# A change to a kernel

A Trainium2 kernel in raw Bass. Each change is traced through the code before it is run; then its result is given, and at the end why.

## The inputs

From the reference program:

~~~python
kernel_name = 'mk_gnn_preln_d4_gnn_r32_743ca8'
~~~

The reference program's inputs, by name, type and shape:

~~~text
x: float32 [625, 512]
src: int32 [20000]
dst: int32 [20000]
edge_type_10: int32 [20000]
edge_weight: float32 [20000]
node_vec1: float32 [625, 1]
L0_gnn_W1: float32 [512, 512]
L0_gnn_b1: float32 [512]
L0_gnn_W2: float32 [512, 512]
L0_gnn_b2: float32 [512]
L1_gnn_W1: float32 [512, 64]
L1_gnn_b1: float32 [64]
L1_gnn_W2: float32 [64, 512]
L1_gnn_b2: float32 [512]
L2_gnn_f_w1: float32 [64, 16]
L2_gnn_f_b1: float32 [16]
L2_gnn_f_w2: float32 [16, 16]
L2_gnn_f_b2: float32 [16]
L2_gnn_s1_w: float32 [4, 16, 512]
L2_gnn_s1_b: float32 [4, 512]
L2_gnn_b1_w: float32 [4, 16, 512]
L2_gnn_b1_b: float32 [4, 512]
L2_gnn_wq: float32 [4, 512, 512]
L2_gnn_bq: float32 [4, 512]
L2_gnn_wk: float32 [4, 512, 512]
L2_gnn_bk: float32 [4, 512]
L2_gnn_wv: float32 [4, 512, 512]
L2_gnn_bv: float32 [4, 512]
L2_gnn_wo: float32 [4, 512, 512]
L2_gnn_bo: float32 [4, 512]
L2_gnn_s2_w: float32 [4, 16, 512]
L2_gnn_s2_b: float32 [4, 512]
L2_gnn_b2_w: float32 [4, 16, 512]
L2_gnn_b2_b: float32 [4, 512]
L2_gnn_m_w1: float32 [4, 512, 512]
L2_gnn_m_b1: float32 [4, 512]
L2_gnn_m_w2: float32 [4, 512, 512]
L2_gnn_m_b2: float32 [4, 512]
L3_gnn_Wq: float32 [2, 512, 512]
L3_gnn_bq: float32 [2, 512]
L3_gnn_Wk: float32 [2, 512, 512]
L3_gnn_bk: float32 [2, 512]
L3_gnn_Wv: float32 [2, 512, 512]
L3_gnn_bv: float32 [2, 512]
L3_gnn_Ws: float32 [2, 512, 512]
L3_gnn_bs: float32 [2, 512]
L3_gnn_W1: float32 [512, 1024]
L3_gnn_b1: float32 [1024]
L3_gnn_W2: float32 [1024, 512]
L3_gnn_b2: float32 [512]
L3_gnn_ln_g: float32 [512]
L3_gnn_ln_b: float32 [512]
~~~

## The kernel

This version passes the check below. Parts that the changes do not touch are left out, as marked.

~~~python
from contextlib import ExitStack
import concourse.bass as bass
import numpy as np
from concourse import mybir
FP32, F32R = mybir.dt.float32, mybir.dt.float32r
BF16, FP16, I32 = mybir.dt.bfloat16, mybir.dt.float16, mybir.dt.int32
ALU = mybir.AluOpType
ACT = mybir.ActivationFunctionType
N, D, E = 625, 512, 20000
TILES, R = 5, 125
C = D // 128
H2 = 314
W = 2 * H2
SLOTS = 4
# ... lines 15 to 17 left out
BLOCKS, HEADS2 = 4, 4
LAYERS, HEADS3 = 2, 8
SCALE2, SCALE3 = float(np.sqrt(D // HEADS2)), float(np.sqrt(D // HEADS3))
# ... lines 21 to 24 left out
COND = 16
ET = E // R
CHUNKS = 5
CT = ET // CHUNKS
PACK = 4096.0
ROUND = 1.5 * 2 ** 23
class Jobs:
    def __init__(self, ring, names, times=1):
        self.filled, self.drained, counts = ring
        self.at = {n: (i % SLOTS, i // SLOTS) for i, n in enumerate(names)}
        assert len(self.at) == len(names)
        self.before = list(counts)
        self.uses = [sum(i % SLOTS == s for i in range(len(names))) for s in range(SLOTS)]
        counts[:] = [b + times * n for b, n in zip(counts, self.uses)]
    def count(self, name, it):
        s, k = self.at[name]
        return it * self.uses[s] + (self.before[s] + k)
    def wait_filled(self, eng, name, it=0):
        s = self.at[name][0]
        eng.wait_ge(self.filled[s], self.count(name, it) + 1)
        return s
    def wait_drained(self, eng, name, it=0):
        eng.wait_ge(self.drained[self.at[name][0]], self.count(name, it) + 1)
    def acquire(self, eng, name, it=0):
        n = self.count(name, it)
        if not isinstance(n, int) or n > 0:
            eng.wait_ge(self.drained[self.at[name][0]], n)
        return self.at[name][0]
class Steps:
    def __init__(self, sem, per_body=0):
        self.sem, self.per_body, self.n, self.it = sem, per_body, 0, 0
    def body(self, it):
        assert isinstance(it, int) and it == 0 or self.n in (0, self.per_body), (self.sem, self.n)
        self.it, self.n = it, 0
    def done(self, ins):
        ins.then_inc(self.sem, 1)
# ... lines 61 to 67 left out
def attention_jobs(heads, spot1, spot2):
    names = []
    for h in range(heads):
        for t in range(TILES):
            names.append(f"s{h}_{t}")
            u = h * TILES + t - LAG
            if u >= 0:
                names.append(f"t{u // TILES}_{u % TILES}")
            if u >= 0 and u % TILES == TILES - 1:
                names += spot1(h)
                names.append(f"pv{u // TILES}")
            if t == TILES - 2:
                names += spot2(h)
    for u in range(heads * TILES - LAG, heads * TILES):
        names.append(f"t{u // TILES}_{u % TILES}")
    return names + [f"pv{heads - 1}"]
def build(nc, a, out):
    sizes = dict(res=10240, mask=12576, w0=16384, w1=16384, w2=16384, yt=20480, qk=20096, v=20480,
                 p=12576, pt=25120, ot=20096, ws=8192, cond=2528, rows=6144, small=4096)
    origin, at = (nc.sbuf_base + 31) // 32 * 32, {}
    for name, size in sizes.items():
        at[name] = origin
        origin += size
    assert origin <= nc.sbuf_usable_end, (origin, nc.sbuf_usable_end)
    def sb(name, region, shape, dtype=FP32, skip=0):
        return nc.alloc_sbuf_tensor_at(name, shape, dtype, offset=at[region] + skip, align_bytes=16)
# ... lines 94 to 102 left out
    ps = [nc.alloc_psum_tensor(f"ps{s}", [128, 1024], FP32) for s in range(SLOTS)]
    def wide(s, p0=0, p1=128):
        return ps[s][p0:p1, :].rearrange("p (a b) -> p a b", a=2)[:, :, 0:H2]
    def blocks(s, n, p=128):
        return ps[s][0:p, 0:128 * n].rearrange("p (a b) -> p a b", a=n)[:, :, 0:R]
# ... lines 108 to 121 left out
    denom = small("denom", [R, SMALL_RING])
    rinv = small("rinv", [R, SMALL_RING])
    b0c = small("b0c", [128, C])
    bq2 = small("bq2", [128, BLOCKS * C])
    bk2 = small("bk2", [128, BLOCKS * C])
    bm2 = small("bm2", [128, BLOCKS * C])
    bq3 = small("bq3", [128, LAYERS * C])
    bk3 = small("bk3", [128, LAYERS * C])
    bs3 = small("bs3", [128, LAYERS * C])
    b1c3 = small("b1c3", [128, 2 * C])
    xn = sb("xn", "p", [R, 2, D])
    y1 = sb("y1", "p", [R, D], skip=2 * D * 4)
    y2 = sb("y2", "p", [R, 2, D], skip=3 * D * 4)
    vtmp = sb("vtmp", "ot", [R, 2, D])
    ftmp = sb("ftmp", "p", [128, 2, W])
    prob = sb("prob", "p", [R, RING_P, W])
    yt = pair("yt", "yt", [128, C, W])
    q = [pair(f"q{n}", "qk", [128, W], 2 * n * W * 4) for n in range(2)]
    k = [pair(f"k{n}", "qk", [128, W], (4 + 2 * n) * W * 4) for n in range(2)]
    v = pair("v", "v", [R, TILES, D])
    ht = pair("ht", "v", [128, C, W])
    pt = pair("pt", "pt", [R, TILES, W])
    ot = pair("ot", "ot", [128, C, W])
    rows = [sb(f"row{n}", "rows", [R, D], FP32, n * D * 4) for n in range(3)]
    cond = sb("cond", "cond", [128, W], F32R)
    ws_raw = sb("ws_raw", "ws", [128, 2, D])
    ws = sb("ws", "ws", [128, 2, D], F32R, 2 * D * 4)
    def sem(name):
        return nc.alloc_semaphore(name)
    def row(ap):
        return ap.rearrange("(a n) -> a n", a=1).to_broadcast([R, D])
# ... lines 153 to 173 stand in the diff
            ins = pe.transpose(ps[s][0:rows_out, 128 * b:128 * b + rows_in], source(b),
                               ident[0:rows_in, 0:rows_in])
        ins.then_inc(jobs.filled[s], 1)
    def t_slice(t):
        return slice(t * R, (t + 1) * R)
    def proj(weights, act):
        return (lambda c: (lambda i, kk: weights[i][:, kk, c * 128:(c + 1) * 128])), (lambda j, kk: act[j][:, kk, :])
    def split_weights(pool, steps, slot, split_sem, pieces=range(C), cols=D):
        for kk in pieces:
            own(pool)
            steps.done(pool.tensor_scalar(w[slot][0][:, kk, 0:cols], w_raw[slot][:, kk, 0:cols], 1.0, 1.0,
                                          ALU.mult, ALU.mult))
            steps.wait(pool)
            pool.tensor_tensor(w[slot][1][:, kk, 0:cols], w_raw[slot][:, kk, 0:cols],
                               w[slot][0][:, kk, 0:cols].bitcast(FP32), ALU.subtract).then_inc(split_sem, 1)
    def dve_stats(dve, steps, t, source, stats_done):
        steps.done(dve.bn_stats(stats[:, t, :], source))
        steps.wait(dve)
        own(dve)
        dve.bn_aggr(mv[:, t, :], stats[:, t, :]).then_inc(stats_done, 1)
    def pool_rstd(pool, steps, t, rstd_done):
        own(pool)
        steps.done(pool.tensor_scalar(rstd[:, t:t + 1], mv[:, t, 1:2], EPS, 1.0, ALU.add, ALU.mult))
        steps.wait(pool)
        steps.done(pool.tensor_tensor(rstd[:, t:t + 1], rstd[:, t:t + 1], neg_half[:, :], ALU.pow))
        steps.wait(pool)
        own(pool)
        pool.tensor_scalar(nmr[:, t:t + 1], mv[:, t, 0:1], rstd[:, t:t + 1], -1.0, ALU.mult,
                           ALU.mult).then_inc(rstd_done, 1)
    def act_hi(act, jobs, name, it, out_ap, in_ap, hi_done, bias=0.0):
        jobs.wait_filled(act, name, it)
        act.activation(out_ap, in_ap, ACT.Identity, bias=bias).then_inc(hi_done, 1)
    def pe_scores(pe, jobs, h, t, it, qs, ks, r0, r1):
        pe_wide(pe, jobs, f"s{h}_{t}", it, lambda i, kk: qs[i][r0:r1, t_slice(t)], lambda j, kk: ks[j][r0:r1, :], 1, R)
    def pe_prob_transposes(pe, jobs, u, it, units, scaled):
        pe.wait_ge(scaled, it * units + u + 1)
# ... lines 210 to 218 stand in the diff
        o = u % SMALL_RING
        own(dve)
        dve.tensor_tensor_reduce(out=halves(prob[:, u % RING_P, :]), in0=wide(s, 0, R),
                                 in1=halves(mask[:, u % TILES, :]), scale=-scale, scalar=1e20, op0=ALU.add,
                                 op1=ALU.min, accum_out=low[:, o:o + 1]).then_inc(jobs.drained[s], 1)
    def act_exp(act, jobs, u, it, exp_done):
        jobs.wait_drained(act, f"s{u // TILES}_{u % TILES}", it)
        o = u % SMALL_RING
        act.activation(prob[:, u % RING_P, :], prob[:, u % RING_P, :], ACT.Exp, bias=low[:, o:o + 1], scale=-1.0,
                       accum_out=denom[:, o:o + 1]).then_inc(exp_done, 1)
    def dve_inverse(dve, steps, u, it, units, exp_done, rinv_done):
        dve.wait_ge(exp_done, it * units + u + 1)
        o = u % SMALL_RING
        steps.done(dve.tensor_scalar(rinv[:, o:o + 1], denom[:, o:o + 1], 1e-16, None, ALU.add))
        steps.wait(dve)
        dve.reciprocal(rinv[:, o:o + 1], rinv[:, o:o + 1]).then_inc(rinv_done, 1)
    def pool_scale(pool, u, it, units, rinv_done, scaled):
        pool.wait_ge(rinv_done, it * units + u + 1)
        o = u % SMALL_RING
        own(pool)
        pool.tensor_scalar(prob[:, u % RING_P, :], prob[:, u % RING_P, :], rinv[:, o:o + 1], 1.0, ALU.mult,
                           ALU.mult).then_inc(scaled, 1)
    def pt_view(part, t):
        return pt[part][:, :, t_slice(t)]
    cnt = sb("cnt", "p", [R, TILES, W])
    ids = [sb(n, "rows", [R, ET], I32, skip) for n, skip in (("dst_i", 0), ("src_i", 640))]
    dstf = sb("dstf", "rows", [R, ET], FP32, 1280)
    srcf = sb("srcf", "rows", [R, ET], FP32, 1920)
    srcm = sb("srcm", "rows", [R, ET], FP32, 2560)
    srcv = sb("srcv", "rows", [R, ET], FP32, 3200)
    upper = sb("upper", "rows", [R, ET], FP32, 3840)
    node = sb("node", "qk", [R, W], FP16)
    OH = 4
    oh_d = sb("oh_d", "qk", [R, OH, W], BF16, 1280)
    oh_s = sb("oh_s", "qk", [R, OH, H2], BF16, 1280 + OH * W * 2)
    above = sb("above", "ws", [R, 2, H2])
    below = sb("below", "ws", [R, 2, H2], FP32, 2 * H2 * 4)
    quotient = sb("quotient", "cond", [R, H2])
    h_pair = pair("h", "yt", [R, TILES, D])
    def bank(n, cols=H2):
        return ps[n // 2][0:R, 512 * (n % 2):512 * (n % 2) + cols]
# ... lines 260 to 270 left out
    with nc.Block() as block:
        @block.sync
        def _(sp):
# ... lines 274 to 286 left out
        def _(pool):
# ... lines 288 to 300 left out
            def add(c):
                for m in range(TILES):
# ... lines 303 to 305 left out
                    pool.tensor_tensor(cnt[:, m, 0:H2], cnt[:, m, 0:H2], below[:, n % 2, :],
                                       ALU.add).then_inc(s_added, 1)
                    pool.tensor_tensor(cnt[:, m, H2:W], cnt[:, m, H2:W], above[:, n % 2, :],
# ... lines 309 to 319 left out
        def _(dve):
# ... lines 321 to 325 left out
            steps.done(dve.tensor_scalar(upper[:], srcf[:], float(H2), None, ALU.is_ge))
            steps.wait(dve)
            dve.tensor_scalar(srcv[:], upper[:], PACK - 1, 1.0, ALU.mult, ALU.add).then_inc(s_idf, 1)
            dve.scalar_tensor_tensor(out=srcm[:], in0=upper[:], scalar=-float(H2), in1=srcf[:], op0=ALU.mult,
# ... lines 330 to 332 left out
            def onehots(tile, o, first):
# ... lines 334 to 337 left out
                dve.tensor_scalar(oh_s[:, o, :], node[:, 0:H2], srcm[:, bass.ds(tile, 1)],
# ... lines 339 to 372 left out
        def _(act):
# ... lines 374 to 381 left out
        def _(pe):
            def edge_tile(c, tile, o, start, stop):
                pe.wait_ge(s_oh, 2 * tile + 2)
                for m in range(TILES):
                    ins = pe.matmul(bank((c * TILES + m) % 8), oh_d[:, o, t_slice(m)], oh_s[:, o, :], start=start,
                                    stop=stop)
                ins.then_inc(s_ohu, 1)
                return ins
            for c in range(CHUNKS):
# ... lines 391 to 397 left out
                for o in range(OH):
                    ins = edge_tile(c, c * CT + CT - OH + o, o, False, o == OH - 1)
                pe.wait_ge(s_ohu, (c + 1) * CT)
                pe.sem_inc(s_cf, 1)
    bi = pair("bi", "pt", [R, TILES, W])
# ... lines 403 to 405 left out
    def ai(part, t):
        return ai_hi[:, t, :] if part == 0 else ai_lo[:, t, :] if t < 3 else ai_lo2[:, t - 3, :]
# ... lines 408 to 412 left out
    r_sum = sb("r_sum", "pt", [R, TILES, HID], FP32, 8 * W * 4)
# ... lines 414 to 422 left out
    noise = sb("noise", "pt", [64, W])
    phase = sb("phase", "pt", [64, W], FP32, W * 4)
    turns = sb("turns", "pt", [64, W], I32, 2 * W * 4)
    angle = sb("angle", "pt", [64, W], FP32, 3 * W * 4)
    emb = sb("emb", "pt", [64, W], FP32, 4 * W * 4)
    pre = sb("pre", "pt", [COND, W], FP32, 5 * W * 4)
    sig = sb("sig", "pt", [COND, W], FP32, 6 * W * 4)
    cond_hi = sb("cond_hi", "pt", [128, W], F32R, 7 * W * 4)
    CONST = 8 * W * 4 + TILES * HID * 4
    act1 = sb("act1", "pt", [32, W], FP32, CONST)
    f_w1 = sb("f_w1", "pt", [64, COND], FP32, CONST + W * 4)
    f_w2 = sb("f_w2", "pt", [COND + 1, 128], FP32, CONST + W * 4 + 64)
    f_b1 = sb("f_b1", "pt", [COND, 1], FP32, CONST + W * 4 + 592)
    freq = sb("freq", "pt", [64, 1], FP32, CONST + W * 4 + 624)
    quarter = sb("quarter", "pt", [64, 1], FP32, CONST + W * 4 + 656)
    shift = sb("shift", "pt", [64, 1], FP32, CONST + W * 4 + 688)
# ... lines 439 to 441 left out
    tail = ["o0", "o1", "c1", "o2", "o3", "y0", "o4", "y1", "r", "y2", "y3", "y4", "c2", "ga"]
# ... lines 443 to 445 left out
    jobs = Jobs(ring, names)
    s_hi, s_ai, s_relu, s_fd = sem("g_hi"), sem("g_ai_split"), sem("g_relu"), sem("g_f_split")
# ... lines 448 to 471 left out
    def split_ws(pool, steps):
        own(pool)
# ... lines 474 to 482 left out
    with nc.Block() as block:
        @block.sync
        def _(sp):
# ... lines 486 to 521 left out
        def _(pool):
# ... lines 523 to 528 left out
            pool.memset(bi[0][:, :, N:W].bitcast(FP32), 0.0).then_inc(s_pad, 1)
            pool.memset(bi[1][:, :, N:W].bitcast(FP32), 0.0).then_inc(s_pad, 1)
# ... lines 531 to 548 left out
            for count, tile, value in ((1, f_w2, 0.0), (2, act1, 1.0)):
                pool.memset(tile[:], value).then_inc(s_k, 1)
                pool.wait_ge(s_k, count)
            for quad in range(2):
                part = slice(32 * quad, 32 * quad + 32)
                steps.done(pool.iota(freq[part, :], [[0, 1]], base=1, channel_multiplier=1,
                                     allow_small_or_imprecise_dtypes=True))
                steps.done(pool.memset(quarter[part, :], 0.25 * quad))
                steps.done(pool.memset(shift[part, :], float(np.pi / 2) * quad))
# ... lines 558 to 573 left out
            for part in yt:
                steps.done(pool.memset(part[:, :, N:W].bitcast(FP32), 0.0))
# ... lines 576 to 580 left out
            for part in pt:
                steps.done(pool.memset(part[:, :, N:W].bitcast(FP32), 0.0))
            steps.wait(pool)
        @block.scalar
        def _(act):
# ... lines 586 to 589 left out
            for t in range(TILES):
# ... lines 591 to 593 left out
                act.activation(bi[0][:, t, 0:N].rearrange("p (a b) -> p a b", a=TILES), blocks(s, TILES, R),
                               ACT.Copy).then_inc(s_hi, 1)
            for c in range(C):
                s = jobs.at[f"g{c}"][0]
# ... lines 598 to 600 left out
            for c in range(C):
                s = jobs.wait_filled(act, f"f{c}")
                if c >= 2:
                    act.wait_ge(s_fd, c - 1)
# ... lines 605 to 614 left out
            for t in range(TILES + 1):
# ... lines 616 to 619 left out
                if t > 0:
                    s = jobs.at[f"y{t - 1}"][0]
# ... lines 622 to 625 left out
            s = jobs.at["ga"][0]
# ... lines 627 to 632 left out
        def _(dve):
            steps = Steps(s_vg)
            hi = 0
            def lo(name, out_ap, in_ap, hi_ap):
# ... lines 637 to 639 left out
                s = jobs.at[name][0]
                dve.tensor_tensor(out_ap, in_ap(s), hi_ap.bitcast(FP32), ALU.subtract).then_inc(jobs.drained[s], 1)
# ... lines 642 to 684 left out
            for t in range(TILES):
                five = lambda ap: ap[:, t, 0:N].rearrange("p (a b) -> p a b", a=TILES)
                lo(f"b{t}", five(bi[1]), lambda s: blocks(s, TILES, R), five(bi[0]))
# ... lines 688 to 691 left out
            for c in range(C):
# ... lines 693 to 695 left out
                dve.tensor_tensor(ft[1][:, c, :], rtmp[:, c % 2, :], ft[0][:, c, :].bitcast(FP32),
                                  ALU.subtract).then_inc(s_fd, 1)
# ... lines 698 to 701 left out
            def residual(name, t):
                s = jobs.wait_filled(dve, name)
                dve.tensor_tensor(x[:, t, :], ps[s][0:R, 0:D], x[:, t, :], ALU.add).then_inc(jobs.drained[s], 1)
# ... lines 705 to 708 left out
                jobs.wait_drained(dve, f"o{t}")
                dve_stats(dve, steps, t, x[:, t, :], s_st)
                if t > 2:
                    lo_y(t - 3)
            for t in range(2, TILES):
                lo_y(t)
                if t == 3:
                    act_one()
            s = jobs.wait_filled(dve, "r")
            dve.wait_ge(s_r1, 16)
            dve.wait_ge(s_pad, 6)
            dve.tensor_tensor(r_sum[:], ps[s][0:R, 0:TILES * HID].rearrange("p (a b) -> p a b", a=TILES),
                              b1row[:].rearrange("p (a b) -> p a b", a=1).to_broadcast([R, TILES, HID]),
                              ALU.add).then_inc(jobs.drained[s], 1)
            jobs.wait_drained(dve, "r")
            steps.done(dve.tensor_scalar(r_act[:], r_sum[:], 0.0, None, ALU.max))
            steps.wait(dve)
            steps.done(dve.tensor_copy(r_nat[0][:, :, 0:HID], r_act[:]))
            steps.wait(dve)
            dve.tensor_tensor(r_nat[1][:, :, 0:HID], r_act[:], r_nat[0][:, :, 0:HID].bitcast(FP32),
                              ALU.subtract).then_inc(s_r, 1)
            lo("ga", halves(gt[1][:]), wide, halves(gt[0][:]))
            dve.wait_ge(s_c2, 2)
            s = jobs.at["c2"][0]
            dve.tensor_tensor(halves(cond[64:128, :]), wide(s, 64, 128), halves(cond_hi[64:128, :].bitcast(FP32)),
                              ALU.subtract).then_inc(jobs.drained[s], 1)
            for t in range(TILES):
                residual(f"p{t}", t)
                jobs.wait_drained(dve, f"p{t}")
                dve_stats(dve, steps, t, x[:, t, :], s_st)
        @block.tensor
# ... lines 740 to 754 stand in the diff
                    cols = slice(half * H2, half * H2 + H2)
                    if name == "c1":
                        ins = pe.matmul(ps[s][0:COND, 512 * half:512 * half + H2], f_w1[:], emb[:, cols], start=True,
                                        stop=True)
                    else:
                        ins = pe.matmul(ps[s][:, 512 * half:512 * half + H2], f_w2[:], act1[0:COND + 1, cols],
                                        start=True, stop=True)
                ins.then_inc(jobs.filled[s], 1)
            def r_tile(t):
                jobs.wait_drained(pe, f"y{t}")
                return matmul3(pe, ps[r_slot][0:R, t * HID:(t + 1) * HID], lambda i, kk: ht1[i][:, kk, t_slice(t)],
                               lambda j, kk: w_l1[1 + j][:, kk * HID:(kk + 1) * HID], C)
            for name in tail[:-1]:
# ... lines 768 to 774 stand in the diff
                    if t >= 2:
                        r_tile(t - 1)
                elif name == "r":
                    pe.wait_ge(s_w2, 1)
                    r_slot = jobs.acquire(pe, "r")
                    r_tile(0)
                elif name == "c1":
                    pe.wait_ge(s_sin, 1)
                    condition(name)
                else:
                    r_tile(TILES - 1).then_inc(jobs.filled[r_slot], 1)
                    pe.wait_ge(s_a1, 1)
                    pe.wait_ge(s_fw, 12 * 16)
                    condition(name)
            pe.wait_ge(s_r, 1)
            pe.wait_ge(s_ai, TILES)
            pe_wide(pe, jobs, "ga", 0, lambda i, kk: r_nat[i][:, kk, :], ai, TILES)
            jobs.wait_drained(pe, "ga")
            for t in range(TILES):
                pe_natural(pe, jobs, f"p{t}", 0, lambda i, kk: gt[i][:, t_slice(t)],
# ... lines 795 to 809 stand in the diff
    s_hi, s_st, s_rs, s_hn = sem("m_hi"), sem("m_stats"), sem("m_rstd"), sem("m_norm")
    s_ex, s_ri, s_sc = sem("m_exp"), sem("m_inverse"), sem("m_scaled")
    s_vh, s_vd, s_fd, s_xb = sem("m_v_hi"), sem("m_v_split"), sem("m_f_split"), sem("m_bias_added")
    s_pm, s_vm, s_xb2, s_w2h = sem("m_pool_steps"), sem("m_dve_steps"), sem("m_bias2_added"), sem("m_w2_hi")
    POOL_STEPS, DVE_STEPS = 2 * 2 * TILES + 6 + 5 * C, 2 * (2 * TILES) + UNITS + C + 0
    def body(eng, run, last_differs):
        n = BLOCKS - 1 if last_differs else BLOCKS
        with eng.Fori(0, n) as it:
            run(it, True)
        if last_differs:
            run(BLOCKS - 1, False)
    with nc.Block() as block:
        @block.sync
        def _(sp):
            for n, name in enumerate(("L2_gnn_bv", "L2_gnn_bo", "L2_gnn_m_b2")):
                load_row(sp, n, name, 0)
            def run(it, more):
                jobs.wait_filled(sp, f"v{TILES - 1}", it)
                load_w(sp, 0, "L2_gnn_wo", it, s_wl2)
                if more:
                    jobs.wait_drained(sp, f"v{TILES - 1}", it)
                    load_row(sp, 0, "L2_gnn_bv", it + 1)
                sp.wait_ge(s_wss, it * 4 + 2)
                load_ws(sp, 2, it)
                if more:
                    sp.wait_ge(s_xb, it * TILES + TILES)
                    load_row(sp, 1, "L2_gnn_bo", it + 1)
                jobs.wait_filled(sp, f"q{HEADS2 - 1}", it)
                load_w(sp, 1, "L2_gnn_m_w1", it, s_wl2)
                jobs.wait_filled(sp, f"k{HEADS2 - 1}", it)
                load_w(sp, 2, "L2_gnn_m_w2", it, s_wl2)
                if more:
# ... lines 842 to 853 left out
        def _(pool):
            steps = Steps(s_pm, POOL_STEPS)
            def run(it, more):
# ... lines 857 to 869 left out
                for u in range(UNITS):
# ... lines 871 to 873 left out
                    if u == 6:
                        jobs.wait_filled(pool, f"n1_{TILES - 1}", it)
# ... lines 876 to 882 left out
                    pool.wait_ge(s_st, it * 2 * TILES + TILES + t + 1)
                    pool_rstd(pool, steps, t, s_rs)
                if more:
                    jobs.wait_filled(pool, f"n2_{TILES - 1}", it)
                    pool.wait_ge(s_wsl, (it * 2 + 3) * WS_DMAS * 16)
                    split_ws(pool, steps)
                    weights(0, 3)
                    steps.end()
            body(pool, run, True)
        def modulate(dve, steps, it, name, t, norm_index):
            s = jobs.wait_filled(dve, name, it)
            dve.wait_ge(s_hn, it * 2 * TILES + norm_index * TILES + t + 1)
            if t > 0:
                jobs.wait_drained(dve, f"{name[:3]}{t - 1}", it)
            steps.done(dve.tensor_tensor(y1[:], xn[:, t % 2, :], ps[s][0:R, 0:D], ALU.mult))
            steps.wait(dve)
            dve.tensor_tensor(y2[:, t % 2, :], y1[:], ps[s][0:R, D:2 * D], ALU.add).then_inc(jobs.drained[s], 1)
        @block.vector
        def _(dve):
            first = Steps(sem("m_dve_first"))
            for t in range(TILES):
                dve_stats(dve, first, t, res[:, t, :], s_st)
            steps = Steps(s_vm, DVE_STEPS)
            def run(it, more):
                steps.body(it)
                def wait_hi(name):
                    dve.wait_ge(s_hi, it * len(hi_index) + hi_index[name] + 1)
                    return jobs.at[name][0]
                def prob_lo(name):
                    if name:
                        t = int(name[3])
                        s = wait_hi(name)
# ... lines 915 to 921 stand in the diff
                    if kind == "n":
                        modulate(dve, steps, it, name, int(name[3]), int(name[1]) - 1)
                    elif kind == "a":
                        t = int(name[3])
                        s = wait_hi(name)
                        dve.tensor_tensor(yt[1][:, :, t_slice(t)], blocks(s, C), yt[0][:, :, t_slice(t)].bitcast(FP32),
                                          ALU.subtract).then_inc(jobs.drained[s], 1)
                    elif kind == "v":
                        t = int(name[1])
                        s = jobs.wait_filled(dve, name, it)
                        dve.wait_ge(s_rows[0], it * 16 + 16)
                        if t >= 2:
                            dve.wait_ge(s_vd, it * TILES + t - 1)
                        dve.tensor_tensor(vtmp[:, t % 2, :], ps[s][0:R, 0:D], rows[0][:], ALU.add).then_inc(jobs.drained[s], 1)
                        if t > 0:
                            v_lo(dve, it, t - 1)
                        if t == TILES - 1:
                            v_lo(dve, it, t)
                    elif kind in "qk":
                        h = int(name[1])
                        s = wait_hi(name)
                        buf, bias = (q, bq2) if kind == "q" else (k, bk2)
                        dve.scalar_tensor_tensor(out=halves(buf[h % 2][1][:]), in0=wide(s),
                                                 scalar=bias[:, bass.ds(it * C + h, 1)],
                                                 in1=halves(buf[h % 2][0][:]).bitcast(FP32), op0=ALU.add,
                                                 op1=ALU.subtract).then_inc(jobs.drained[s], 1)
                    elif kind == "s":
                        u = int(name[1]) * TILES + int(name[3])
                        dve_scores(dve, jobs, u, it, 1 / SCALE2)
                        if u > 0:
                            dve_inverse(dve, steps, u - 1, it, UNITS, s_ex, s_ri)
                        held = prob_lo(held)
# ... lines 954 to 962 left out
                    elif kind == "o":
                        t = int(name[1])
                        dve.wait_ge(s_xb, it * TILES + t + 1)
                        residual(dve, steps, it, name, t)
                for c in range(C):
                    dve.wait_ge(s_w2h, it * C + c + 1)
                    dve.tensor_tensor(w[2][1][:, c, :], w_raw[2][:, c, :], w[2][0][:, c, :].bitcast(FP32),
                                      ALU.subtract).then_inc(s_wsp[2], 1)
                    for t in range(c, TILES, C):
                        dve.wait_ge(s_hn, it * 2 * TILES + 2 * TILES)
                        dve.wait_ge(s_rows[2], it * 16 + 16)
                        dve.tensor_tensor(res[:, t, :], res[:, t, :], rows[2][:], ALU.add).then_inc(s_xb2, 1)
                    jobs.wait_drained(dve, f"f{c}", it)
                    steps.done(dve.tensor_copy(ht[0][:, c, :], ftmp[:, c % 2, :]))
                    steps.wait(dve)
                    dve.tensor_tensor(ht[1][:, c, :], ftmp[:, c % 2, :], ht[0][:, c, :].bitcast(FP32),
                                      ALU.subtract).then_inc(s_fd, 1)
                for t in range(TILES):
                    dve.wait_ge(s_xb2, it * TILES + TILES)
                    residual(dve, steps, it, f"p{t}", t)
                steps.end()
            def v_lo(dve, it, t):
                dve.wait_ge(s_vh, it * TILES + t + 1)
                dve.tensor_tensor(v[1][:, t, :], vtmp[:, t % 2, :], v[0][:, t, :].bitcast(FP32),
                                  ALU.subtract).then_inc(s_vd, 1)
            def residual(dve, steps, it, name, t):
                s = jobs.wait_filled(dve, name, it)
                dve.tensor_tensor(res[:, t, :], ps[s][0:R, 0:D], res[:, t, :], ALU.add).then_inc(jobs.drained[s], 1)
                jobs.wait_drained(dve, name, it)
                dve_stats(dve, steps, t, res[:, t, :], s_st)
            body(dve, run, False)
# ... lines 994 to 1000 stand in the diff
                        t, first = int(name[3]), name[1] == "1"
                        index = 0 if first else TILES
                        act.wait_ge(s_rs, it * 2 * TILES + index + t + 1)
                        if t >= 2:
                            jobs.wait_drained(act, f"{name[:3]}{t - 2}", it)
                        act.activation(xn[:, t % 2, :], res[:, t, :], ACT.Identity, bias=nmr[:, t:t + 1],
                                       scale=rstd[:, t:t + 1]).then_inc(s_hn, 1)
                    elif kind == "a":
                        act_hi(act, jobs, name, it, yt[0][:, :, t_slice(int(name[3]))], blocks(s, C), s_hi)
                    elif kind == "v":
                        t = int(name[1])
                        jobs.wait_drained(act, name, it)
                        act.wait_ge(s_xs, TILES * 16)
                        act.activation(v[0][:, t, :], vtmp[:, t % 2, :], ACT.Copy).then_inc(s_vh, 1)
                    elif kind in "qk":
                        h = int(name[1])
                        buf, bias = (q, bq2) if kind == "q" else (k, bk2)
                        act_hi(act, jobs, name, it, halves(buf[h % 2][0][:]), wide(s), s_hi, bias[:, bass.ds(it * C + h, 1)])
                    elif kind == "s":
                        act_exp(act, jobs, int(name[1]) * TILES + int(name[3]), it, s_ex)
                    elif kind == "t":
                        act_hi(act, jobs, name, it, pt_view(0, int(name[3])), blocks(s, TILES, R), s_hi)
                    elif kind == "p":
                        act_hi(act, jobs, name, it, halves(ot[0][:, int(name[2]), :]), wide(s), s_hi)
                for c in range(C):
                    act.wait_ge(s_wl2[2], it * 32 + 32)
                    act.activation(w[2][0][:, c, :], w_raw[2][:, c, :], ACT.Copy).then_inc(s_w2h, 1)
                    s = jobs.wait_filled(act, f"f{c}", it)
                    if c >= 2:
                        act.wait_ge(s_fd, it * C + c - 1)
                    act.activation(halves(ftmp[:, c % 2, :]), wide(s), ACT.Relu,
                                   bias=bm2[:, bass.ds(it * C + c, 1)]).then_inc(jobs.drained[s], 1)
            body(act, run, False)
        @block.tensor
        def _(pe):
            def weights_ready(n, it, which):
                pe.wait_ge(s_wsp[n], it * 2 * C + which * C)
            def run(it, more):
                lhs_q, rhs_y = proj(w[1], yt)
                lhs_k, _ = proj(w[2], yt)
                for name in names:
                    kind = name[0]
                    if kind == "n":
                        t = int(name[3])
                        pe.wait_ge(s_wss, it * 4 + 2 * int(name[1]))
                        s = jobs.acquire(pe, name, it)
                        for n in range(2):
                            ins = pe.matmul(ps[s][0:R, D * n:D * n + D], cond[:, t_slice(t)], ws[:, n, :], start=True,
                                            stop=True)
                        ins.then_inc(jobs.filled[s], 1)
                    elif kind == "a":
                        t = int(name[3])
                        jobs.wait_drained(pe, f"n{name[1:]}", it)
                        pe_transposes(pe, jobs, name, it, lambda b: y2[:, t % 2, b * 128:(b + 1) * 128], C, R, 128)
                    elif kind == "v":
                        t = int(name[1])
                        if t == 0:
                            weights_ready(0, it, 1)
                        jobs.wait_drained(pe, f"a1_{t}", it)
                        pe_natural(pe, jobs, name, it, lambda i, kk: yt[i][:, kk, t_slice(t)],
                                   lambda j, kk: w[0][j][:, kk, :], C)
                    elif kind in "qk":
                        h = int(name[1])
                        if h == 0:
                            weights_ready(1 if kind == "q" else 2, it, 1)
                        pe_wide(pe, jobs, name, it, (lhs_q if kind == "q" else lhs_k)(h), rhs_y, C)
                    elif kind == "s":
                        h, t = int(name[1]), int(name[3])
                        if t == 0:
                            jobs.wait_drained(pe, f"q{h}", it)
                            jobs.wait_drained(pe, f"k{h}", it)
                        pe_scores(pe, jobs, h, t, it, q[h % 2], k[h % 2], 0, 128)
                    elif kind == "t":
                        pe_prob_transposes(pe, jobs, int(name[1]) * TILES + int(name[3]), it, UNITS, s_sc)
                    elif name[:2] == "pv":
                        h = int(name[2])
                        if h == 0:
                            pe.wait_ge(s_vd, it * TILES + TILES)
                        pe_values(pe, jobs, h, h, it)
# ... lines 1080 to 1102 stand in the diff
    enc = sb("enc", "ot", [128, C, W])
    acc = sb("acc", "ot", [128, C, W], FP32, C * W * 4)
    jobs = Jobs(ring, [f"a{t}" for t in range(TILES)])
    s_x, s_st, s_rs, s_hn, s_sum = sem("e_x_loaded"), sem("e_stats"), sem("e_rstd"), sem("e_norm"), sem("e_sum")
    s_hi, s_enc, s_pad, s_sp = sem("e_hi"), sem("e_enc"), sem("e_pads"), sem("e_spilled")
    s_pe_, s_ve_ = sem("e_pool_steps"), sem("e_dve_steps")
    s_wl3 = [sem(f"l3_w{n}_loaded") for n in range(3)]
    s_wsp3 = [sem(f"l3_w{n}_split") for n in range(3)]
    s_mask, s_row3 = sem("mask_loaded"), [sem(f"l3_row{n}_loaded") for n in range(3)]
    def load_row3(sp, n, src):
        sp.dma_start(rows[n][:], src).then_inc(s_row3[n], 16)
    with nc.Block() as block:
        @block.sync
        def _(sp):
            sp.dma_start(x[:], x_spill).then_inc(s_x, 16)
            for n, name in enumerate(("L3_gnn_Wv", "L3_gnn_Wq", "L3_gnn_Wk")):
                load_w(sp, n, name, 0, s_wl3)
            sp.dma_start(mask[:], mask_spill).then_inc(s_mask, 16)
            load_row3(sp, 0, block_of("L3_gnn_bv", 0).to_broadcast([R, D]))
            sp.wait_ge(s_sum, TILES)
            sp.dma_start(x_spill, x[:]).then_inc(s_sp, 16)
            sp.wait_ge(s_sp, 16)
        @block.gpsimd
        def _(pool):
            steps = Steps(s_pe_)
            pool.memset(enc[:, :, N:W], 0.0).then_inc(s_pad, 1)
            for t in range(TILES):
                pool.wait_ge(s_st, t + 1)
                pool_rstd(pool, steps, t, s_rs)
            pool.wait_ge(s_wl3[0], 16)
            split_weights(pool, steps, 0, s_wsp3[0])
        @block.vector
        def _(dve):
# ... lines 1136 to 1141 left out
            for t in range(TILES):
                dve.wait_ge(s_hi, t + 1)
                s = jobs.at[f"a{t}"][0]
# ... lines 1145 to 1147 left out
        def _(act):
# ... lines 1149 to 1157 left out
        def _(pe):
# ... lines 1159 to 1165 left out
    names = [f"v{t}" for t in range(TILES)] + ["q0", "k0"] + attention_jobs(HEADS3, spot1, spot2)
    jobs = Jobs(ring, names, LAYERS)
    UNITS3 = HEADS3 * TILES
    hi_index3 = {n: i for i, n in enumerate(n for n in names if n[0] in "qkt")}
    into_acc = {c: [n for n in names if n in (f"w{c}", f"pv{2 * c}", f"pv{2 * c + 1}")] for c in range(C)}
# ... lines 1171 to 1182 left out
    with nc.Block() as block:
        @block.sync
        def _(sp):
# ... lines 1186 to 1208 left out
        def _(pool):
# ... lines 1210 to 1228 left out
        def _(dve):
            steps = Steps(s_vt, UNITS3)
            dve.sem_inc(s_xt, 1)
            def run(it):
                steps.body(it)
                def wait_hi(name):
                    dve.wait_ge(s_hi, it * len(hi_index3) + hi_index3[name] + 1)
                    return jobs.at[name][0]
# ... lines 1237 to 1247 left out
                for name in names:
# ... lines 1249 to 1251 left out
                    if kind == "v":
# ... lines 1253 to 1257 left out
                        dve.tensor_tensor(xn[:, t % 2, :], ps[s][0:R, 0:D], rows[0][:], ALU.add).then_inc(jobs.drained[s], 1)
# ... lines 1259 to 1282 left out
                    else:
# ... lines 1284 to 1287 left out
                        before = into_acc[c][:into_acc[c].index(name)]
# ... lines 1289 to 1304 left out
        def _(act):
            def run(it):
# ... lines 1307 to 1309 left out
                for name in names:
                    kind = name[0]
                    s = jobs.at[name][0]
# ... lines 1313 to 1331 left out
        def _(pe):
            def run(it):
                pe.wait_ge(s_xt, it * C + 1)
                ops = {n: proj(w[slot], yt) for n, slot in (("q", 1), ("k", 2), ("w", 0))}
                for name in names:
                    kind = name[0]
                    if kind == "v":
# ... lines 1339 to 1341 left out
                        pe_natural(pe, jobs, name, it, lambda i, kk: yt[i][:, kk, t_slice(t)],
                                   lambda j, kk: w[0][j][:, kk, :], C)
                    elif kind in "qkw":
# ... lines 1345 to 1349 left out
                        lhs, rhs = ops[kind]
                        pe_wide(pe, jobs, name, it, lhs(c), rhs, C)
# ... lines 1352 to 1366 left out
    z = sb("z", "pt", [R, TILES, D])
    nrm = sb("nrm", "pt", [R, TILES, D], FP32, TILES * D * 4)
# ... lines 1369 to 1372 left out
    jobs = Jobs(ring, names)
    s_st, s_rs, s_hn, s_hi, s_fd = sem("d_stats"), sem("d_rstd"), sem("d_norm"), sem("d_hi"), sem("d_f_split")
    s_pd, s_vd_, s_n, s_nb, s_xo = sem("d_pool_steps"), sem("d_dve_steps"), sem("d_affine"), sem("d_bias_added"), sem("d_xo_loaded")
    s_xs, s_o, s_out = sem("d_residual"), sem("d_result"), sem("d_stored")
    def lo_t(dve, t):
        dve.wait_ge(s_hi, t + 1)
        s = jobs.at[f"a{t}"][0]
        dve.tensor_tensor(yt[1][:, :, t_slice(t)], blocks(s, C), yt[0][:, :, t_slice(t)].bitcast(FP32),
                          ALU.subtract).then_inc(jobs.drained[s], 1)
    def hi_t(act, t):
        s = jobs.at[f"a{t}"][0]
        act_hi(act, jobs, f"a{t}", 0, yt[0][:, :, t_slice(t)], blocks(s, C), s_hi)
    with nc.Block() as block:
        @block.sync
        def _(sp):
# ... lines 1388 to 1398 left out
        def _(pool):
# ... lines 1400 to 1415 left out
        def _(dve):
            steps = Steps(s_vd_)
            def affine(t, n, out_ap):
# ... lines 1419 to 1423 left out
                dve.tensor_tensor(out_ap, y1[:], rows[2][:], ALU.add).then_inc(s_n, 1)
# ... lines 1425 to 1434 left out
            for c in range(2 * C):
# ... lines 1436 to 1438 left out
                dve.tensor_tensor(ut[1][:, c, :], ftmp[:, c % 2, :], ut[0][:, c, :].bitcast(FP32),
                                  ALU.subtract).then_inc(s_fd, 1)
# ... lines 1441 to 1445 left out
            for t in range(TILES):
                s = jobs.wait_filled(dve, f"p{t}")
                dve.tensor_tensor(z[:, t, :], ps[s][0:R, 0:D], nrm[:, t, :], ALU.add).then_inc(jobs.drained[s], 1)
# ... lines 1449 to 1458 left out
        def _(act):
            for t in range(TILES):
                s = jobs.wait_filled(act, f"n{t}")
                act.activation(z[:, t, :], ps[s][0:R, 0:D], ACT.Copy).then_inc(jobs.drained[s], 1)
# ... lines 1463 to 1473 left out
            for c in range(2 * C):
                s = jobs.wait_filled(act, f"f{c}")
                if c >= 2:
                    act.wait_ge(s_fd, c - 1)
# ... lines 1478 to 1482 left out
        def _(pe):
# ... lines 1484 to 1489 left out
            for c in range(2 * C):
                if c % C == 0:
                    pe.wait_ge(s_wsp3[1 + c // C], C * (LAYERS + 1))
                lhs, rhs = proj(w[1 + c // C], yt)
                pe_wide(pe, jobs, f"f{c}", 0, lhs(c % C), rhs, C)
            pe.wait_ge(s_fd, 2 * C)
            pe.wait_ge(s_wsp3[0], C * (2 * LAYERS + 1))
            pe.wait_ge(s_wsp3[1], C * (LAYERS + 2))
            for t in range(TILES):
                pe_natural(pe, jobs, f"p{t}", 0, lambda i, kk: ut[i][:, kk, t_slice(t)],
                           lambda j, kk: w[kk // C][j][:, kk % C, :], 2 * C)
STOP = 2
def dump(nc, out, t):
    s = nc.alloc_semaphore("dump")
    with nc.Block() as block:
        @block.sync
        def _(sp):
# ... lines 1507 to 1527 left out
~~~

## The check

Each version is built for the chip and then run in the instruction-level simulator with its race detector on. The run must end, and the outputs must be finite and agree with the reference within bounds. A version can fail by a data race, a semaphore race, a deadlock, NaN or inf, wrong values, a read of memory that it has not written, or a refusal by the build. The simulator fills memory that was never written with NaN and refuses most reads of bytes that still belong to an earlier tile.

## Change 1, to the kernel above

~~~diff
--- before.py
+++ after.py
@@ -153,21 +153,26 @@
     s_own = sem("waits_of_their_own")
     def own(eng):
         eng.sem_inc(s_own, 1)
-    def matmul3(pe, out_ap, lhs, rhs, count, last=None):
+    def matmul3(pe, out_ap, lhs, rhs, count, ready=None):
         for kk in range(count):
+            if ready:
+                if kk == 0:
+                    own(pe)
+                ready(kk)
             for n, (i, j) in enumerate(PASSES):
                 ins = pe.matmul(out_ap, lhs(i, kk), rhs(j, kk), start=kk == 0 and n == 0,
                                 stop=kk == count - 1 and n == 2)
         return ins
-    def pe_wide(pe, jobs, name, it, lhs, rhs, count, m=128):
+    def pe_wide(pe, jobs, name, it, lhs, rhs, count, m=128, ready=None, parts=(0, 1)):
+        s = jobs.acquire(pe, name, it) if 0 in parts else jobs.at[name][0]
+        for half in parts:
+            ins = matmul3(pe, ps[s][0:m, 512 * half:512 * half + H2], lhs,
+                          lambda j, kk: rhs(j, kk)[:, H2 * half:H2 * half + H2], count, None if half else ready)
+        if 1 in parts:
+            ins.then_inc(jobs.filled[s], 1)
+    def pe_natural(pe, jobs, name, it, lhs, rhs, count, ready=None):
         s = jobs.acquire(pe, name, it)
-        for half in range(2):
-            ins = matmul3(pe, ps[s][0:m, 512 * half:512 * half + H2], lhs,
-                          lambda j, kk: rhs(j, kk)[:, H2 * half:H2 * half + H2], count)
-        ins.then_inc(jobs.filled[s], 1)
-    def pe_natural(pe, jobs, name, it, lhs, rhs, count):
-        s = jobs.acquire(pe, name, it)
-        matmul3(pe, ps[s][0:R, 0:D], lhs, rhs, count).then_inc(jobs.filled[s], 1)
+        matmul3(pe, ps[s][0:R, 0:D], lhs, rhs, count, ready).then_inc(jobs.filled[s], 1)
     def pe_transposes(pe, jobs, name, it, source, count, rows_in, rows_out):
         s = jobs.acquire(pe, name, it)
         for b in range(count):
@@ -210,9 +215,12 @@
         pe_transposes(pe, jobs, f"t{u // TILES}_{u % TILES}", it,
                       lambda b: prob[:, u % RING_P, b * R:(b + 1) * R], TILES, R, R)
     def pe_values(pe, jobs, h, c, it):
-        jobs.wait_drained(pe, f"t{h}_{TILES - 1}", it)
-        pe_wide(pe, jobs, f"pv{h}", it, lambda i, kk: v[i][:, kk, c * 128:(c + 1) * 128],
-                lambda j, kk: pt[j][:, kk, :], TILES)
+        for part, tile in ((0, 2), (1, TILES - 1)):
+            jobs.wait_drained(pe, f"t{h}_{tile}", it)
+            if part == 0:
+                own(pe)
+            pe_wide(pe, jobs, f"pv{h}", it, lambda i, kk: v[i][:, kk, c * 128:(c + 1) * 128],
+                    lambda j, kk: pt[j][:, kk, :], TILES, parts=(part,))
     def dve_scores(dve, jobs, u, it, scale):
         name = f"s{u // TILES}_{u % TILES}"
         s = jobs.wait_filled(dve, name, it)
@@ -740,15 +748,14 @@
         def _(pe):
             for t in range(TILES):
                 pe_transposes(pe, jobs, f"b{t}", 0, lambda b: cnt[:, b, t_slice(t)], TILES, R, R)
-            jobs.wait_drained(pe, f"b{TILES - 1}")
             for c in range(C):
                 pe_wide(pe, jobs, f"g{c}", 0, lambda i, kk: h_pair[i][:, kk, c * 128:(c + 1) * 128],
-                        lambda j, kk: bi[j][:, kk, :], TILES)
-            jobs.wait_drained(pe, f"g{C - 1}")
+                        lambda j, kk: bi[j][:, kk, :], TILES,
+                        ready=None if c else lambda kk: jobs.wait_drained(pe, f"b{kk}"))
             lhs, rhs = proj(w[0], agg)
             for c in range(C):
-                pe_wide(pe, jobs, f"f{c}", 0, lhs(c), rhs, C)
-            pe.wait_ge(s_fd, C)
+                pe_wide(pe, jobs, f"f{c}", 0, lhs(c), rhs, C,
+                        ready=None if c else lambda kk: jobs.wait_drained(pe, f"g{kk}"))
             def condition(name):
                 s = jobs.acquire(pe, name)
                 for half in range(2):
@@ -768,7 +775,8 @@
                 t = int(name[1]) if name != "r" else 0
                 if name[0] == "o":
                     pe_natural(pe, jobs, name, 0, lambda i, kk: ft[i][:, kk, t_slice(t)],
-                               lambda j, kk: w[1][j][:, kk, :], C)
+                               lambda j, kk: w[1][j][:, kk, :], C,
+                               None if t else lambda kk: pe.wait_ge(s_fd, kk + 1))
                 elif name[0] == "y":
                     pe.wait_ge(s_hn, TILES + t + 1)
                     pe_transposes(pe, jobs, name, 0, lambda b: res[:, t, b * 128:(b + 1) * 128], C, R, 128)
@@ -795,15 +803,14 @@
                            lambda j, kk: w_l1[1 + j][:, W2COL:W2COL + D], 1)
     if STOP == 3:
         return dump(nc, out, res)
-    names = ["n1_0", "a1_0"]
-    for t in range(1, TILES):
-        names += [f"n1_{t}", f"a1_{t}", f"v{t - 1}"]
-    names += [f"v{TILES - 1}", "q0", "k0"]
+    names = ["n1_0", "n1_1", "a1_0", "n1_2", "a1_1", "v0", "n1_3", "a1_2", "v1", "n1_4", "a1_3", "v2", "a1_4", "v3", "v4"]
+    names += ["q0", "k0"]
     attn = attention_jobs(HEADS2, lambda h: [f"q{h + 1}"] if h + 1 < HEADS2 else [],
                           lambda h: ["q1", "k1"] if h == 0 else [f"k{h + 1}"] if h + 1 < HEADS2 else [])
     names += attn
-    ln2 = ["o0", "o1", "o2", "n2_0", "a2_0", "o3", "n2_1", "a2_1", "o4", "n2_2", "a2_2", "n2_3", "a2_3", "n2_4", "a2_4"]
-    names += ln2 + [f"f{c}" for c in range(C)] + [f"p{t}" for t in range(TILES)]
+    ln2 = ["o0", "o1", "n2_0", "o2", "n2_1", "a2_0", "o3", "n2_2", "a2_1", "o4", "n2_3", "a2_2", "n2_4"]
+    names += ln2 + ["f0", "f1", "a2_3", "a2_4", "f2", "f3"] + [f"p{t}" for t in range(TILES)]
+    before_p = [n for n in names if n[0] != "f" and n not in {f"p{t}" for t in range(TILES)}]
     jobs = Jobs(ring, names, BLOCKS)
     UNITS = HEADS2 * TILES
     hi_index = {n: i for i, n in enumerate(n for n in names if n[0] in "aqkt" or n[:2] == "pv")}
@@ -915,7 +922,7 @@
                         dve.tensor_tensor(pt_view(1, t), blocks(s, TILES, R), pt_view(0, t).bitcast(FP32),
                                           ALU.subtract).then_inc(jobs.drained[s], 1)
                 held = None
-                for name in names[:names.index("f0")]:
+                for name in before_p:
                     kind = name[0]
                     if kind != "s":
                         held = prob_lo(held)
@@ -994,7 +1001,7 @@
         @block.scalar
         def _(act):
             def run(it, more):
-                for name in names[:names.index("f0")]:
+                for name in before_p:
                     kind = name[0]
                     s = jobs.at[name][0]
                     if kind == "n":
@@ -1080,23 +1087,27 @@
                     elif kind == "o":
                         t = int(name[1])
                         if t == 0:
-                            jobs.wait_drained(pe, f"pv{HEADS2 - 1}", it)
                             weights_ready(0, it, 2)
                         pe_natural(pe, jobs, name, it, lambda i, kk: ot[i][:, kk, t_slice(t)],
-                                   lambda j, kk: w[0][j][:, kk, :], C)
+                                   lambda j, kk: w[0][j][:, kk, :], C,
+                                   None if t else lambda kk: jobs.wait_drained(pe, f"pv{kk}", it))
                     elif kind == "f":
                         c = int(name[1])
                         if c == 0:
+                            jobs.wait_drained(pe, "a2_2", it)
+                            weights_ready(1, it, 2)
+                        if c == 2:
                             jobs.wait_drained(pe, f"a2_{TILES - 1}", it)
-                            weights_ready(1, it, 2)
-                        pe_wide(pe, jobs, name, it, lhs_q(c), rhs_y, C)
+                            for early in range(2):
+                                pe_wide(pe, jobs, f"f{early}", it, lhs_q(early), rhs_y, C, parts=(1,))
+                        pe_wide(pe, jobs, name, it, lhs_q(c), rhs_y, C, parts=(0,) if c < 2 else (0, 1))
                     else:
                         t = int(name[1])
                         if t == 0:
-                            pe.wait_ge(s_fd, it * C + C)
                             weights_ready(2, it, 2)
                         pe_natural(pe, jobs, name, it, lambda i, kk: ht[i][:, kk, t_slice(t)],
-                                   lambda j, kk: w[2][j][:, kk, :], C)
+                                   lambda j, kk: w[2][j][:, kk, :], C,
+                                   None if t else lambda kk: pe.wait_ge(s_fd, it * C + kk + 1))
             body(pe, run, False)
     if STOP == 4:
         return dump(nc, out, res)
~~~

### Trace

1. The diff, hunk by hunk.
   - `matmul3` swaps the unused `last` for `ready(kk)`, with `own(pe)` before the first call.
   - `pe_wide` gains `ready` and `parts`; acquire goes with half 0, the `filled` increment with half 1. `pe_natural` gains `ready`.
   - `pe_values` runs half 0 after `t{h}_2` has drained and half 1 after `t{h}_4`.
   - GNN tensor stream: three whole waits (`b4`, `g3`, `s_fd >= C`) become one wait per kk inside `g0`, `f0`, `o0`.
   - Layer 2: `names` is reordered, `a2_3` and `a2_4` stand between `f1` and `f2`, and `before_p` replaces `names[:names.index("f0")]` for the vector and scalar streams.
   - Layer 2 tensor stream: `o0` waits per `pv{kk}`, `f0`/`f1` are split in halves, `p0` waits per `s_fd` value.

2. Helpers. Half 0 writes columns 0:314 of `ps[s]` and half 1 columns 512:826, each inside its own 2 KiB bank. Each group starts with `start=kk == 0 and n == 0`, so a start in one bank leaves the other group's bits alone; the Trainium skill (PSUM) limits the clearing to the bank written. `None if half else ready` gives waits to half 0 only; half 1 follows on the same queue. `ins` is always bound before its `then_inc`. `s_own` has no printed wait, so extra increments from the tensor queue satisfy nothing visible.

3. `pe_values`. Half 0 reads `pt[j][:, kk, 0:314]` for all five kk. Tile t writes columns 125t to 125t+125 of every kk, so columns 0:314 need tiles 0, 1 and 2 (tile 2 is 250:375). Are tiles 0 and 1 covered by the wait on tile 2? The vector stream drains them in name order, and its `lo` write follows the scalar `hi` write through `wait_hi`. Tiles 3 and 4 write 375:625, disjoint from 0:314. Half 1 reads 314:628 after `t{h}_4`; the pads come from `part[:, :, N:W]` memsets as before. Does head h+1 overwrite `pt` too early? `t{h+1}_0` is transposed after `pv{h}` on the tensor queue, and its `hi` waits on that `filled`. The Trainium skill (TensorE) has matmuls complete in program order, which closes this for layers 2 and 3 alike.

4. GNN `g0`. `bi[0][:, t, 0:N]` is written per t and drained by `lo(f"b{t}", ...)`; `g0` at kk reads `bi[j][:, kk, :]` after `b{kk}`. The index agrees. The last wait, `b4`, precedes the end of half 0, so half 1 and `g1` to `g3` inherit it. The pads `bi[:, :, N:W]` are ordered through `s_pad`, whose early wait stands in an omitted line.

5. GNN `f0` and `o0`. `f0` needs chunk kk of `agg`, awaited by `g{kk}`; all four have drained before `f0` can be filled, so no consumer starts earlier than before. `o0` reads `ft[i][:, kk, ...]` after `s_fd >= kk + 1`; that increment sits on the `ft[1][:, c, :]` write, which itself reads `ft[0]`. Later tail entries follow `o0`. Did the removed waits also order the weights? `w[0]` and `w[1]` have no direct wait in this tensor stream. The lines that split them are omitted, so whether the removed waits ordered them is not seen here. This stays a risk, not a finding.

6. Layer 2 prefix. Old and new prefixes both hold 17 names, so attention slots stay as they were. `y2` has two slots: `n1_2` overwrites slot 0, read by the `a1_0` transposes. The vector order is `n1_0, n1_1, a1_0, n1_2`, and its `a1_0` step waits on a scalar copy that waits for that transpose. The same holds for `n1_3` after `a1_1` and `n1_4` after `a1_2`. `xn` is guarded for t >= 2 by the drain of t-2. `vtmp` keeps its `s_vd` guard through the adjacent `v3, v4`.

7. Layer 2 second norm. The order `n2_0, o2, n2_1, a2_0, o3, n2_2, a2_1, o4, n2_3, a2_2, n2_4` again puts `a2_{t-2}` before `n2_t`. `n2_t` needs the statistics of `o{t}`: `o0` before `n2_0`, up to `o4` before `n2_4`. `xn` and `y1` share bytes with `prob`; the `n2_0` write follows `s_rs`, hence `o0`, hence the last probability transposes on the tensor queue.

8. `f` split. `f0` half 0 reads `yt` columns 0:314, tiles 0 to 2, after `a2_2` drained; `a2_3` and `a2_4` write 375:625. Slots: `f0` takes `o4`'s, `f1` `n2_3`'s, `a2_3` `a2_2`'s, `a2_4` `n2_4`'s, `f2` `f0`'s. Can `f2` block on `f0` for ever? Before `f2` acquires, the `early` loop fills both `f0` and `f1`, after `a2_4` has drained. The scalar stream then finishes `before_p` and drains `f0`. The cycle does not exist. `weights_ready(1, it, 2)` now stands ahead of `a2_3`; the printed pool tail depends on `o` statistics and `n2_4`, all earlier on the tensor queue. Omitted pool lines place the split itself.

9. `ftmp` covers bytes 0 to 5024 of `p`, over `xn` and part of `y1` (4096 to 6144). Could the scalar write for `f0` hit `xn` while `n2_4` is still read? The scalar stream passes `a2_4` first, whose transposes wait for the `n2_4` drain. `before_p` keeps `pv` names and drops only `f` and `p0` to `p4`; `hi_index` follows the same order as the scalar increments. The multiset of names is unchanged, so step counts such as `DVE_STEPS` still hold: 20 + 20 + 4.

10. `o0` and `p0`. `ot` chunk kk comes from `pv{kk}`, matching the `int(name[2])` index, and the vector drain covers both parts. `ht` chunk kk is ready at `it * C + kk + 1`. `weights_ready(2, it, 2)` keeps its value, and p1 to p4 follow p0, which has seen all of `s_fd`. No wait value reaches past what its stream emits: the last is `it * C + 4`.

11. Per-slot semaphores. `drained[s]` is raised by the vector stream for `a2` and the scalar stream for `f`, but each next job in a slot fills only after the acquire, so increments in one slot stay ordered.

12. Weighing. No printed line yields a race, deadlock or wrong index. The riskiest new access is `f0` half 0 reading `yt` beside the writes of `a2_3`; `wait_drained(pe, "a2_2", it)` and the disjoint columns close it. The residual risk is a transitive weight or pad wait in the GNN block, which would show as a data race. The forecast is a pass.

Verdict before the run: it passes the check (chance of passing: 82 in 100).

### Result

The version passed the check.

## Why change 1 passed

A near version failed with a data race:

~~~text
RaceCondition: Single-core race (core 0)
READ(pt_hi_98) without proper synchronization with prior op WRITE(pt_hi_98) which is Activation instruction #123, but this READ is only synchronized with Activation instructions through #122.
Prior Instruction I-4562 : ACT Activation wait:S[slot3_filled]>=R[Activation_tmp_4559] out=[dt.float32r@pt_hi_98_set+250:[[3140, 125], [628, 5], [1, 125]]] in=[dt.float32@ps3_set:[[1024, 125], [128, 5], [1, 125]], 0, 1, 0] func=ActivationFunctionType.Identity  update:S[m_hi]++1
[cut]
~~~

From that version to this one:

~~~diff
--- before.py
+++ after.py
@@ -216,7 +216,10 @@
                       lambda b: prob[:, u % RING_P, b * R:(b + 1) * R], TILES, R, R)
     def pe_values(pe, jobs, h, c, it):
-        pe_wide(pe, jobs, f"pv{h}", it, lambda i, kk: v[i][:, kk, c * 128:(c + 1) * 128],
-                lambda j, kk: pt[j][:, kk, :], TILES,
-                ready=lambda t: jobs.wait_drained(pe, f"t{h}_{t}", it))
+        for part, tile in ((0, 2), (1, TILES - 1)):
+            jobs.wait_drained(pe, f"t{h}_{tile}", it)
+            if part == 0:
+                own(pe)
+            pe_wide(pe, jobs, f"pv{h}", it, lambda i, kk: v[i][:, kk, c * 128:(c + 1) * 128],
+                    lambda j, kk: pt[j][:, kk, :], TILES, parts=(part,))
     def dve_scores(dve, jobs, u, it, scale):
         name = f"s{u // TILES}_{u % TILES}"
~~~

The split of `pe_values` is where this could most easily have broken. In `pt[part][:, :, t_slice(t)]` a probability tile t fills columns 125t to 125t+125 of every kk block, while the product for one kk reads columns 0:314 or 314:628 of that block. So kk indexes a block and t a column range; they are different axes.

The near version waited with `ready=lambda t: jobs.wait_drained(pe, f"t{h}_{t}", it)`, one tile per kk. At kk = 0 that wait covered only tile 0, yet the product reads columns that tiles 1 and 2 write. Its message shows this: the unsynchronized write is at `pt_hi_98_set+250` with pattern `[628, 5], [1, 125]`, which is tile 2 in all five blocks, and the read was ordered only through Activation #122, one short of #123.

Here `for part, tile in ((0, 2), (1, TILES - 1))` waits for tile 2 before columns 0:314 (tiles 0 to 2 end at 375) and for tile 4 before the rest. The vector stream drains tiles in order after the scalar write, so one wait covers the earlier tiles. The rule comes from the code's indexing and the message. By contrast `b{kk}` writes `bi[0][:, t, 0:N]`, a whole block, so waiting per kk is right there.

The trace in hindsight. Step 3 decided it: "columns 0:314 need tiles 0, 1 and 2 (tile 2 is 250:375)" is what the near version violated. Step 8 applies the same column count to `f0`. Step 7 is right that "`xn` and `y1` share bytes with `prob`": all three are placed in region `p`. 

Steps 4, 5 and 8 leaned on left-out lines for the early `s_pad` wait, the splits of the GNN weights and the pool's split. The pass settles these for the simulator's schedule and detector; the chip was not run.

To carry over. When a whole-buffer wait is split into per-piece waits, check that the wait's index runs along the axis the reader slices: a producer that writes a column range of every block cannot be awaited block by block.
